# A change to a kernel

A Trainium2 kernel in raw Bass. Each change is traced through the code before it is run; then its result is given, and at the end why.

## The inputs

From the reference program:

~~~python
kernel_name = 'mk_macaron_d1_jaxref_r8_3e8491'
~~~

The reference program's inputs, by name, type and shape:

~~~text
L0_attn_x: float32 [8, 256, 256]
L0_attn_wq_idx: float32 [256, 2048]
L0_attn_wk_idx: float32 [256, 128]
L0_attn_w_iw: float32 [256, 16]
L0_attn_wq: float32 [256, 2048]
L0_attn_wk: float32 [256, 128]
L0_attn_wv: float32 [256, 128]
L0_attn_wo: float32 [2048, 256]
L0_ffn_gate_w: float32 [256, 8]
L0_ffn_w_gate: float32 [8, 256, 176]
L0_ffn_w_up: float32 [8, 256, 176]
L0_ffn_w_down: float32 [8, 176, 256]
L0_ffn_sw_gate: float32 [256, 352]
L0_ffn_sw_up: float32 [256, 352]
L0_ffn_sw_down: float32 [352, 256]
~~~

## The kernel

This version passes the check below. Parts that the changes do not touch are left out, as marked.

~~~python
import numpy as np
import concourse.bass as bass
import concourse.mybir as mybir
from collections import Counter
from contextlib import ExitStack
T = 2048
D = 256
DW = D + 2
NG = 4
GT = 512
NH = 16
NE = 8
HE = 176
NT = 39
# ... lines 15 to 29 left out
def order():
    def bring(*names):
        return [("bring", q) for q in names]
# ... lines 33 to 155 left out
    def fill3(s, late):
# ... lines 157 to 160 left out
        elif (s, late) == (1, 1):
            yield from split("act", "dve", ("wqi", 6)) + bring(("sm", 2), ("wo", 0))
        elif (s, late) == (2, 0):
            yield ("gain", 0, 1, 1)
        elif (s, late) == (2, 1):
            yield from split("act", "dve", ("wqi", 7))
        elif (s, late) == (3, 1):
            yield from split("act", "dve", ("sm", 2), ("wo", 0)) + [("gain", 0, 3, 0)]
# ... lines 169 to 175 stand in the diff
            if h == when:
                yield from split("act", "dve", name)
        for name, (when, _) in coming.items():
            if h == when:
                yield from bring(name)
    pieces = [("wq", 3), ("wo", 1), ("wq", 4), ("wo", 2), ("wq", 5), ("wo", 3), ("wq", 6), ("wo", 4), ("wq", 7), ("wo", 5),
# ... lines 182 to 205 left out
    def drip(k):
        out = left[:k]
        del left[:k]
        return out
    nextq = [0]
    def ahead_to(U):
        while nextq[0] <= min(U, 63):
# ... lines 213 to 219 stand in the diff
        yield ("l", 1, h)
        if h % 2:
            yield from drip(1)
        if h == 14:
# ... lines 224 to 233 stand in the diff
        rest = lambda g, p: [(p, "m1", 4 * g, 4, 4 * g)]
        half = lambda g, i: [("half", "m1", g, i, 1 + i)]
        first, second, third = [], [], []
        for i, U0 in enumerate((20, 21, 35, 37, 51, 52)):
# ... lines 238 to 282 left out
    for U in range(64):
        g, u = divmod(U, 16)
        gi, hi = divmod(U + 34, 16)
# ... lines 286 to 289 left out
        if U in (1, 2):
            first.append(("stats", "a", 10 + 2 * U, 2, 10 + 2 * U))
        elif U in (4, 6):
# ... lines 293 to 301 left out
        if u == 15 and g + 1 < NG:
            yield ("project", 1, g + 1)
        if u == 14 and g < 2:
            yield ("flip", "q", g + 1, 3, 4)
        if U == 13:
            yield ("flip", "a", 3, 3, 4)
# ... lines 308 to 319 stand in the diff
                yield from [("l", gi, 1), ("qi", gi, 2)]
            else:
                yield ("l", gi, hi)
        if 0 < u < 14 and U < 32 or u == 15 or U in (32, 33, 49):
            yield from ahead_to(U + 2 if U < 33 else U + 3)
        yield ("scale", U)
        if U < 32 and u < 13 and u != 1 and (u == 3 or u % 4 != 3):
# ... lines 327 to 332 stand in the diff
        yield from ahead_to(U + 2 if U < 32 else U + 3)
        if idx and u == 0:
            yield ("l", gi, 2)
        if U < len(pieces):
            yield from high(pieces[U])
# ... lines 338 to 340 left out
        if U in (8, 9):
# ... lines 342 to 387 left out
    yield from (st for st in shared(1, [3], fill6, 1) if st != ("tm", 1, 3, 0))
# ... lines 389 to 391 left out
def slot(key, g):
    return {"m0": (0, 2, 1, 3), "a": (0, 1, 1, 1), "q": (0, 0, 0, 1), "m1": (4, 5, 0, 1)}[key][g]
def turned(which, g):
    return "q" if which and g in (1, 2) else "a"
# ... lines 396 to 398 left out
def banks(st):
    kind = st[0]
    if kind == "flip":
        return st[3:5]
    if kind == "half":
        return (st[4],)
    if kind in ("logits", "untwist"):
        return (st[3],)
    if kind == "count":
        return (st[3],)
    if kind == "offs":
        return (st[2],)
    if kind in ("gu", "gv"):
        c = task(st)
        return ((2 + c % 2,) if kind == "gv" else (c % 2,) if st[1:] in APART else (c % 2, 2 + c % 2))
    if kind in ("turn_x", "hidden", "turn_g", "sink"):
        return ({"turn_x": 0, "hidden": 2, "turn_g": 4, "sink": 6}[kind] + st[2] % 2,)
    if kind == "project":
        return ((3 if st[2] < 3 else 0, 0 if st[2] < 2 else 5)[st[1]],)
    if kind == "q":
        return (5 if st[1] < 3 else 0,)
    if kind == "qi":
# ... lines 421 to 429 stand in the diff
    return ()
def tally(stages):
    n, at, whole = Counter(), {}, {}
    for st in stages:
        at[st] = dict(n)
        kind = st[0]
# ... lines 436 to 438 left out
        if kind in ("split", "hi"):
            n["hi", st[2]] += 1
        if kind in ("split", "lo"):
            n["lo", st[3 if kind == "split" else 2]] += 1
        if kind in ("flip", "half"):
# ... lines 444 to 448 left out
        if kind in ("deposit", "sum"):
# ... lines 450 to 461 left out
    def wait_ge(self, sem, value):
        if value > self.had.get(sem.name, 0):
            self.e.wait_ge(sem, value)
            self.had[sem.name] = value
def macaron_kernel(nc, x, cst_in, row_in, gw_in, wsh_in, wex_in, wqi_in, ws_in, wiw_in, wq_in, wo_in, out):
# ... lines 467 to 477 left out
    with ctx:
        def sb(name, shape, dt=f32, stack=ctx):
            return stack.enter_context(nc.sbuf_tensor(name, shape, dt))
        def dram(name, shape, dt=f32):
            return nc.dram_tensor(name, shape, dt, kind="Internal").ap()
# ... lines 483 to 489 left out
        def f(ap):
            return ap.bitcast(f32)
        X = sb("X", [128, 16, D])
        with ExitStack() as fs:
            XN23 = sb("XN23", [128, 2, 4, DW], f32, fs)
        with ExitStack() as fs:
            RAW = sb("RAW", [128, 31232], f32, fs)
        RT = sb("RT", [128, 7168], f32r)
        RR = sb("RR", [128, 24064], f32r)
        R1 = RR[:, 0:21504]
        RAWT, RAWR = RAW[:, 0:7168], RAW[:, 7168:31232]
        stage = sb("stage", [128, 2, 768])
        xn = sb("xn", [128, 4, DW])
        xh = sb("xh", [128, 2, 2, GT], f32r)
        xl = sb("xl", [128, 2, 2, GT], f32r)
        ident = sb("ident", [128, 128])
        onesb = sb("onesb", [128, 128], bf16)
        upperb = sb("upperb", [128, 128], bf16)
        SEL = sb("SEL", [128, 16, NE], bf16)
        TOT = sb("TOT", [128, 4, NE], bf16)
        XI = sb("XI", [128, 2, 16], u32)
        IDX = sb("IDX", [128, 8], u32)
        TAGS = sb("TAGS", [128, 2, 16, 2])
        W2 = TAGS[:, :, :, 0]
        gws = sb("gws", [128, 2, 2 * NE], f32r)
        wiws = sb("wiws", [128, 2, 2 * NH], f32r)
        PA = sb("PA", [128, 2816])
        ROW = sb("ROW", [128, 120])
        st6 = sb("st", [128, 16, 6])
        mv = sb("mv", [128, 16, 2])
        nt = sb("nt", [128, 16, 4])
        PS = [ctx.enter_context(nc.psum_tensor(f"ps{i}", [128, 512], f32)) for i in range(8)]
        XG = [dram(f"xg{n}", [SPARE + 128, DW]) for n in range(2)]
        YR = [dram(f"yr{n}", [2 * T + 128 * NT, D]) for n in range(2)]
        KEPT = dram("kept", [NE, 128, BLOCK])
# ... lines 525 to 537 left out
        LG, O1, O2, EX, MS, T1, T2, m1, m2, k1, m1x, ts8, CUT, OC, CF, NUM, BE, IB, BS, gw, wiw, upper = small.values()
# ... lines 539 to 541 left out
        class Work:
            def __init__(self, FA, RA):
                F = lambda o, *shape: carve(FA, o, shape)
# ... lines 545 to 554 left out
        with ExitStack() as fs:
            A = lambda name, shape, dt=f32: sb(name, shape, dt, fs)
            SP = A("SP", [128, 2, 2, 384])
            W = [PA[:, 2048:2816], A("W", [128, 768])]
# ... lines 559 to 561 left out
            QIH = R1[:, 18944:19200].rearrange("p (b n) -> p b n", b=2)
            QIL = R1[:, 19200:19456].rearrange("p (b n) -> p b n", b=2)
            QH = R1[:, 19456:20480].rearrange("p (r b n) -> p r b n", r=4, b=2)
            QL = R1[:, 20480:21504].rearrange("p (r b n) -> p r b n", r=4, b=2)
# ... lines 566 to 572 stand in the diff
            with ExitStack() as gs:
                KIH, KIL = sb("KIH", [128, GT], f32r, gs), sb("KIL", [128, GT], f32r, gs)
                IW = sb("IW", [128, 4, NH], f32, gs)
            with ExitStack() as gs:
                K2 = sb("K2", [128, 4, DW], f32, gs)
            I, IM = PA[:, 0:768], PA[:, 768:1536]
            KIF, QIF = carve(PA, 1536, (2, 128)), carve(PA, 1792, (2, 128))
        with ExitStack() as fs:
            FA = sb("FA", [128, 4362], f32, fs)
            M1 = Work(FA, sb("RA", [128, 3072], f32r, fs))
        MOE = [M0, M1]
        BLANK = [stage[:].rearrange("p a b -> p (a b)")[:, 512:512 + DW], stage[:, 0, 0:DW]]
        IDLE = stage[:, 1, 2:256].bitcast(bf16)
        LT = [stage[0:2 * NE, 0, 0:GT], stage[0:2 * NE, 1, 256:256 + GT]]
# ... lines 587 to 592 stand in the diff
        SLOTS = [(xh[:, k], xl[:, k]) for k in range(2)]
        SLOTS += [(carve(a_, o, (2, GT)), carve(a_, o + 1024, (2, GT)))
                  for a_, o in ((RT, 2064), (RT, 4112), (RT, 4608), (RR, 21504))]
        names = ["x0", "x1", "x2", "x3", "ident", "upper", "gw", "iwl", "row", "full0", "full1", *(f"raw{i}" for i in range(19)), "hi_act", "hi_pool", "lifted",
                 "eps", "var", "mean", "offset", "spread", "rooted", "padded",
                 "lo_dve", "lo_pool", "ones", "upperb", "blank", "rstd", "xn_dve", "xn_act", "xt", "xh",
                 "ghi", "gates", "warm", "turnable", "gate", "selected", "cnt", "xi", "cntr", "offc", "offp", "off", "shifted", "expd", "raised", "idx",
# ... lines 600 to 606 stand in the diff
        S = {q: ctx.enter_context(nc.semaphore(f"s_{q}")) for q in names}
        block = ctx.enter_context(nc.Block())
        def weight(name):
            what, k = name[0], name[-1]
            if what == "sm":
                return ws_in[:, 256 * k:256 * k + 256], 256, (RR[:, 23552:24064] if k == 2 else
                                                              RT[:, 6144 + 512 * k:6656 + 512 * k])
            if what in ("sh", "dn"):
                return wsh_in[k], 768, (RR, RT)[name[1]][:, 1536 * k:1536 * k + 1536]
            if what == "ex":
                _, n, e, p = name
                w, o = (704, 0) if p == 0 else (512, 704)
                a = PLACES[n][e] + 2 * o
                return wex_in[e][:, o:o + w], w, RR[:, a:a + 2 * w]
            if what == "wqi":
                return wqi_in[k], 512, (RR[:, 15360 + 1024 * k:16384 + 1024 * k] if k > 5 else
                                        RT[:, 1024 * k:1024 * k + 1024])
            src, arena = {"wq": (wq_in, R1), "wo": (wo_in, R1[:, 8192:16384])}[what]
            return src[k], 512, arena[:, 1024 * k:1024 * k + 1024]
# ... lines 626 to 628 left out
        for st in stages:
            if st[0] == "bring" and st[1][0] not in ("sh", "ex"):
                k = 1 if st[1] in (("wo", 5), ("wo", 6), ("wo", 7)) else len(landed) % 2
                landed[st[1]] = (k, used[k] + 1, held.get(k))
                used[k] += 1
                held[k] = st[1]
        def plain_parts(n, g):
# ... lines 636 to 641 stand in the diff
                raw = room(("sh", 0, name[2]), 768)[:, cols]
                return dst[:, 0:768][:, cols], dst[:, 768:1536][:, cols], raw
            return dst[:, 0:w], dst[:, w:2 * w], room(name, w)
        def hi_of(name):
            eng, value = upper_of[name]
            return S["hi_" + eng], value
        def lo_of(name):
            eng, value = stored[name]
            return S["lo_" + eng], value
# ... lines 651 to 658 left out
        def settled(lane, m, g):
            num = min(8 * BATCHES[m][[g in q for q in BATCHES[m]].index(True)][-1] + 8 + NE - 1, NT)
            for k in range(4):
                lane.wait_ge(S[f"yst{k}"], 16 * (m * len(range(k, NT, 4)) + len(range(k, num, 4))))
        def own(name):
            return name[2] if name[0] in ("sh", "dn") else 3 + 2 * name[2] + name[3]
        def room(name, w):
            if name[0] == "sh":
                o = 1536 * name[2] + 768
                return (RAWR, RAWT)[name[1]][:, o:o + 768]
            if name[0] == "ex":
                _, n, e, p = name
                o = PLACES[n][e] + (1408 if p else 0) + w
                return RAWR[:, o:o + w]
            return SHELF[landed[name][0]][:, 0:w]
# ... lines 674 to 680 left out
        for st in stages:
# ... lines 682 to 690 left out
        for st in stages:
# ... lines 692 to 698 left out
        def drained(st, bank):
            return S[f"bank{bank}"], at[st].get(("bank", bank), 0) + 1
# ... lines 701 to 715 left out
        def _(e):
# ... lines 717 to 724 left out
            def plain(o, a, c, start=True, stop=True):
                return e.matmul(o, a, c, start=start, stop=stop, skip_group_check=True)
            def split_x(w, o, h, key, g):
                H, L = SLOTS[slot(key, g)]
                return [(w[:, o + 128 * dc:o + 128 * dc + 128], w[:, h + o + 128 * dc:h + o + 128 * dc + 128],
                         H[:, dc, :], L[:, dc, :]) for dc in range(2)]
            def narrow(bank, key, g, w, k):
                H, L = SLOTS[slot(key, g)]
                for i in range(4):
                    o, tok = 2 * k * i, slice(128 * i, 128 * i + 128)
                    for dc in range(2):
                        plain(PS[bank][:, o:o + 2 * k], H[:, dc, tok], w[:, dc, :], dc == 0, False)
                        ins = plain(PS[bank][:, o:o + k], L[:, dc, tok], w[:, dc, 0:k], False, dc == 1)
                return ins
# ... lines 739 to 742 left out
            for st in stages:
                kind, a, n = st[0], st[1:], at[st]
                def free(bank):
                    t.wait_ge(S[f"bank{bank}"], n.get(("bank", bank), 0))
                    t.wait_ge(S["xres"], n.get(("emptied", bank), 0))
                if kind in ("flip", "half"):
# ... lines 749 to 752 left out
                    src = NORMED[buffer(key, g)]
# ... lines 754 to 763 left out
                elif kind == "logits" and a[0] == 0:
# ... lines 765 to 767 left out
                    H, L = SLOTS[slot("m0", g)]
# ... lines 769 to 854 left out
                elif kind == "hidden":
# ... lines 856 to 868 left out
                    for dc in range(2):
                        H, L = (v[:, j % 3, 128 * dc:128 * dc + 128] for v in (MOE[m].XTH, MOE[m].XTL))
# ... lines 871 to 874 left out
                elif kind == "turn_g":
                    m, j = a
                    t.wait_ge(*drained(("hidden", m, j), 2 + j % 2))
# ... lines 878 to 883 left out
                elif kind == "sink":
                    m, j = a
                    t.wait_ge(*drained(("turn_g", m, j), 4 + j % 2))
                    if j == 0 and m == 0:
                        for x_ in range(NE):
                            t.wait_ge(*lo_of(("ex", 0, x_, 1)))
# ... lines 890 to 892 left out
                    H, L = MOE[m].GTH[:, j % 2, :], MOE[m].GTL[:, j % 2, :]
# ... lines 894 to 897 left out
                    ins.then_inc(S["sink"], 1)
                elif kind == "project":
# ... lines 900 to 903 left out
                    t.wait_ge(*lo_of(("sm", which)))
                    w = weight(("sm", which))[2]
                    H, L = SLOTS[slot(key, g)]
                    bank = banks(st)[0]
                    free(bank)
# ... lines 909 to 938 stand in the diff
                    bank = banks(st)[0]
                    key = turned(kind == "q", g)
                    for done in x_split(key, g):
                        t.wait_ge(*done)
                    t.wait_ge(*lo_of(("wqi" if kind == "qi" else "wq", h // 2)))
                    free(bank)
                    three(PS[bank][:, :], split_x(w, o, 512, key, g)).then_inc(S["qip" if kind == "qi" else "qp"], 1)
                elif kind == "l":
                    g, h = a
                    bank = banks(("qi", g, h))[0]
                    t.wait_ge(S["kf"], at["project", 0, g].get("project", 0) + 1)
                    t.wait_ge(*drained(("project", 0, g), banks(("project", 0, g))[0]))
                    t.wait_ge(S["qif"], 16 * g + h + 1)
                    t.wait_ge(*drained(("qi", g, h), bank))
                    F, H, L = (QF[:, h % 4], QH[:, h % 4], QL[:, h % 4]) if g < 2 else (QIF, QIH, QIL)
                    for b in range(2):
                        free(1 + b)
                        products(1 + b, b, F, H, L, KIF, KIH, KIL).then_inc(S["lgp"], 1)
                elif kind == "scores":
# ... lines 958 to 960 left out
                    t.wait_ge(S["kf"], at["project", 1, g]["project"] + 1)
                    t.wait_ge(*drained(("project", 1, g), banks(("project", 1, g))[0]))
                    for i in range(2):
                        h = 2 * j + i
                        t.wait_ge(S["qf"], 16 * g + h + 1)
                        t.wait_ge(*drained(("q", 16 * g + h), banks(("q", 16 * g + h))[0]))
                        free(1 + i)
                        products(1 + i, b, QF[:, h % 4], QH[:, h % 4], QL[:, h % 4], KF, KH, KL).then_inc(S["sc"], 1)
                elif kind == "flip_p":
# ... lines 970 to 972 left out
                    for i in range(2):
                        free(3 + i)
                        for z in range(3):
                            ins = e.transpose(PS[3 + i][:, 128 * z:128 * z + 128],
                                              SP[:, k, i, 128 * z:128 * z + 128], ident[:])
                        ins.then_inc(S["pt"], 1)
                elif kind == "pv":
# ... lines 980 to 986 stand in the diff
                    o2 = PS[5][:, :].rearrange("p (h n) -> p h n", h=2)
                    three(o2[:, :, :], [(VH[:, 2 * b, :], VL[:, 2 * b, :], PTH[:, :, 0:256], PTL[:, :, 0:256])],
                          True, False)
                    three(o2[:, :, 128:256], [(VH[:, 2 * b + 1, :], VL[:, 2 * b + 1, :], PTH[:, :, 256:384],
                                               PTL[:, :, 256:384])], False, True).then_inc(S["ov"], 1)
                elif kind == "wo":
# ... lines 993 to 996 left out
                    t.wait_ge(*drained(("pv", U), 5))
                    if j == 0:
                        free(bank)
                    for i in range(2):
                        h = 2 * j + i
                        t.wait_ge(*lo_of(("wo", h // 2)))
# ... lines 1003 to 1013 left out
        def _(e):
            t = Lane(e)
            def copy(o, i):
                return e.activation(o, i, ACT.Copy)
            for st in stages:
                kind, a, n = st[0], st[1:], at[st]
                if kind in ("flip", "half"):
                    key, g = a[0:2]
                    t.wait_ge(*x_unread(key, g))
                    for i, (dc, bank) in enumerate(enumerate(a[2:4]) if kind == "flip" else [a[2:4]]):
                        t.wait_ge(S["xt"], n.get("turned", 0) + 1 + i)
                        copy(SLOTS[slot(key, g)][0][:, dc, :], PS[bank][:, :]).then_inc(S["xh"], 1)
                elif kind == "logits" and a[0] == 0:
# ... lines 1027 to 1029 left out
                    copy(LT[g % 2], PS[bank][0:2 * NE, :]).then_inc(S[f"bank{bank}"], 1)
                elif kind == "gates":
                    t.wait_ge(S["gw"], 16)
                    copy(gws[:, :, 0:NE], gw).then_inc(S["ghi"], 1)
                    t.wait_ge(S["iwl"], 16)
                    copy(wiws[:, :, 0:NH], wiw).then_inc(S["ghi"], 1)
                elif kind == "centre" and a[3] == "act":
                    key, g, o, _, from_, num = a
                    t.wait_ge(S["rstd"], n["moments"])
# ... lines 1039 to 1044 stand in the diff
                    elif (key, g) == ("m1", 1):
                        t.wait_ge(S["lgp"], 128)
                        t.wait_ge(S["acc"], 256)
                    elif (key, g) == ("m1", 2):
                        t.wait_ge(S["bias"], 16)
                    elif (key, g) == ("m1", 3):
                        t.wait_ge(S["y"], 64)
                    for i in range(from_, from_ + num):
                        ins = e.activation(NORMED[buffer(key, g)][:, i, 0:D], X[:, 4 * g + i, :], ACT.Identity,
                                           bias=nt[:, o + i, 2:3], scale=nt[:, o + i, 3:4])
                    ins.then_inc(S["xn_act"], 1)
                elif kind in ("split", "hi") and a[1] == "act":
# ... lines 1057 to 1062 left out
                    elif name[0] in ("wqi", "sm") or name == ("wo", 0):
                        t.wait_ge(S["sink"], NT)
                    high, _, raw = halves_of(name)
                    copy(high, raw).then_inc(S["hi_act"], 1)
                elif kind == "lift":
                    _, w, dst = weight(a[0])
                    t.wait_ge(*lo_of(a[0]))
                    copy(dst[64:128, 256:512], f(dst[64:128, 768:1024])).then_inc(S["lifted"], 1)
# ... lines 1071 to 1073 left out
                elif kind == "root":
# ... lines 1075 to 1077 left out
                    e.activation(nt[:, o:o + num, 1], mv[:, o:o + num, 1], ACT.Sqrt, bias=EPSC).then_inc(S["rooted"], 1)
# ... lines 1079 to 1088 left out
                elif kind == "squares":
                    g = a[0]
                    t.wait_ge(S["offset"], 1)
                    for i in range(4):
                        ins = e.activation(M0.XS[i][:, 0:D], X[:, 4 * g + i, :], ACT.Square, scale=1.0 / 16,
                                           bias=nt[:, 4 * g + i, 2:3], accum_out=mv[:, 4 * g + i, 1:2])
# ... lines 1095 to 1118 left out
                elif kind == "turn_x":
# ... lines 1120 to 1125 left out
                    copy(MOE[m].XTH[:, j % 3, :], PS[j % 2][:, 0:256]).then_inc(S["xth"], 1)
# ... lines 1127 to 1134 left out
                elif kind == "turn_g":
# ... lines 1136 to 1138 left out
                    t.wait_ge(S["sink"], c - 1)
                    copy(MOE[m].GTH[:, j % 2, :], PS[4 + j % 2][:, 0:256]).then_inc(S["gth"], 1)
                elif kind == "sink" and (a[1] % 2 == 0 or a[0] == 1 and a[1] >= 26):
                    m, j = a
                    t.wait_ge(S["sink"], NT * m + j + 1)
                    t.wait_ge(S[f"yst{j % 4}"], 16 * (stores(m, j) - 1))
                    copy(MOE[m].YS[:, j % 4, :], PS[6 + j % 2][:, 0:256]).then_inc(S[f"bank{6 + j % 2}"], 1)
                elif kind == "attention":
# ... lines 1147 to 1149 left out
                    for k in range(4):
                        t.wait_ge(S[f"yst{k}"], 16 * len(range(k, NT, 4)))
# ... lines 1152 to 1154 left out
                elif kind == "project":
# ... lines 1156 to 1158 left out
                    t.wait_ge(S["kproj"], c + 1)
                    t.wait_ge(S["lgp"], 2 * n.get("l", 0) if which == 0 else 0)
                    t.wait_ge(S["sc"], 2 * n.get("scores", 0) if which == 1 else 0)
                    bank = banks(st)[0]
# ... lines 1163 to 1176 stand in the diff
                        c = 16 * g + h
                        t.wait_ge(S["qip"], c + 1)
                        if g < 2:
                            F, H = QF[:, h % 4], QH[:, h % 4]
                            t.wait_ge(S["lgp"], 2 * (c - 3))
                        else:
                            F, H = QIF, QIH
                            t.wait_ge(S["lgp"], 2 * c)
                    else:
                        c = a[0]
                        h = c % 16
                        F, H = QF[:, h % 4], QH[:, h % 4]
                        t.wait_ge(S["qp"], c + 1)
                        t.wait_ge(S["lgp"], 58 + 2 * h if c < 4 else 0)
                        t.wait_ge(S["sc"], 4 * ((c - 4) // 2) + 3 + c % 2 if c >= 4 else 0)
                    p2 = PS[banks(st)[0]][:, :].rearrange("p (b z n) -> p b z n", b=2, z=2)
                    copy(F, p2[:, :, 0, :]).then_inc(S["qif" if kind == "qi" else "qf"], 1)
                    copy(H, p2[:, :, 1, :]).then_inc(S["qih" if kind == "qi" else "qh"], 1)
                elif kind == "l":
                    c = n.get("l", 0)
# ... lines 1197 to 1204 stand in the diff
                    k = U % 2
                    for i in range(2):
                        t.wait_ge(*drained(st, 1 + i))
                        for z in range(2):
                            w, o = 128 * (z + 1), 128 * z
                            ins = e.activation(SP[:, k, i, o:o + w], SP[:, k, i, o:o + w], ACT.Exp, scale=-1.0,
                                               bias=NB[:, k, 2 * i + z:2 * i + z + 1],
                                               accum_out=SM[:, k, 2 * i + z:2 * i + z + 1])
                    ins.then_inc(S["exp"], 1)
                elif kind == "flip_p":
                    U = a[0]
                    for i in range(2):
                        t.wait_ge(S["pt"], 2 * U + i + 1)
                        t.wait_ge(S["ov"], U)
                        copy(PTH[:, i, :], PS[3 + i][:, 0:384]).then_inc(S["pth"], 1)
                elif kind == "pv":
                    U = a[0]
                    t.wait_ge(S["ov"], U + 1)
                    t.wait_ge(S["y"], U)
                    copy(OH, PS[5][:, :]).then_inc(S["oh"], 1)
        @block.vector
        def _(e):
# ... lines 1227 to 1229 left out
            def then(ins):
                own[0] += 1
                ins.then_inc(S["dve"], 1)
                return own[0]
            def after(value):
                t.wait_ge(S["dve"], value)
            def tt(o, p, q, alu):
                return e.tensor_tensor(o, p, q, alu)
            def ts(o, i, p, q, o1, o2=ALU.bypass):
                return e.tensor_scalar(o, i, p, q, o1, o2) if q is not None else e.tensor_scalar(o, i, p, None, o1)
            for st in stages:
# ... lines 1241 to 1309 left out
                elif kind == "centre" and a[3] == "dve":
                    key, g, o, _, from_, num = a
                    t.wait_ge(S["rstd"], n["moments"])
                    t.wait_ge(S["xt"], n.get(("flipped", buffer(key, g)), 0))
# ... lines 1314 to 1320 left out
                    ins.then_inc(S["xn_dve"], 1)
                elif kind in ("split", "lo") and a[-1] == "dve":
                    name = a[0]
                    t.wait_ge(*hi_of(name))
                    if name[0] == "dn":
                        t.wait_ge(S["down"], PLAIN)
                    high, low, raw = halves_of(name)
                    tt(low, raw, f(high), ALU.subtract).then_inc(S["lo_dve"], 1)
                elif kind in ("flip", "half"):
                    key, g = a[0:2]
                    H, L = SLOTS[slot(key, g)]
                    for i, (dc, bank) in enumerate(enumerate(a[2:4]) if kind == "flip" else [a[2:4]]):
                        t.wait_ge(S["xh"], n.get("turned", 0) + 1 + i)
                        tt(L[:, dc, :], PS[bank][:, :], f(H[:, dc, :]), ALU.subtract).then_inc(S[f"bank{bank}"], 1)
                elif kind == "untwist":
# ... lines 1336 to 1338 left out
                    two = PS[bank][:, 0:128].rearrange("p (t k e) -> p t k e", k=2, e=NE)
# ... lines 1340 to 1342 left out
                    tt(LG[:, r, :], LG[:, r, :], two[:, :, 1, :], ALU.add).then_inc(S[f"bank{bank}"], 1)
                elif kind == "logits" and a[0] == 1:
                    m, g, bank = a
                    t.wait_ge(S["gate"], n.get("logits", 0) + 1)
                    t.wait_ge(S["lgp"], 128)
                    t.wait_ge(S["bias"], 16)
                    t.wait_ge(S["weights"], 2)
                    two = PS[bank][:, 0:64].rearrange("p (t k e) -> p t k e", k=2, e=NE)
# ... lines 1351 to 1353 left out
                    tt(LG[:, 4 * g:4 * g + 4, :], LG[:, 4 * g:4 * g + 4, :], two[:, :, 1, :], ALU.add).then_inc(
                        S[f"bank{bank}"], 1)
                elif kind in ("pick", "sel"):
# ... lines 1357 to 1362 left out
                    for g in groups:
                        b = LOGITS[m, g]
                        t.wait_ge(*drained(b, b[3]))
# ... lines 1366 to 1555 left out
                elif kind == "turn_g":
                    m, j = a
                    bank = 4 + j % 2
                    t.wait_ge(S["gth"], NT * m + j + 1)
                    tt(MOE[m].GTL[:, j % 2, :], PS[bank][:, 0:256], f(MOE[m].GTH[:, j % 2, :]),
                       ALU.subtract).then_inc(S[f"bank{bank}"], 1)
                elif kind == "sink" and a[1] % 2 == 1 and not (a[0] == 1 and a[1] >= 26):
                    m, j = a
                    t.wait_ge(S["sink"], NT * m + j + 1)
                    t.wait_ge(S[f"yst{j % 4}"], 16 * (stores(m, j) - 1))
                    e.tensor_copy(MOE[m].YS[:, j % 4, :], PS[7][:, 0:256]).then_inc(S["bank7"], 1)
                elif kind == "sum":
# ... lines 1568 to 1573 left out
                    tt(xs, xs, BACK[k][:, rows[0]:rows[-1] + 1, :], ALU.add).then_inc(S["xres"], 1)
                    for i in rows:
                        wrote[4 * g + i] = n["xres"] + 1
                elif kind == "attention":
                    t.wait_ge(S["down"], n["down"])
                    t.wait_ge(S["kept"], 16 * NE)
                    t.wait_ge(S["gth"], NT)
                    for k in range(4):
                        t.wait_ge(S[f"yst{k}"], 16 * len(range(k, NT, 4)))
# ... lines 1583 to 1585 left out
                elif kind == "project":
                    which, g = a
                    c = n.get("project", 0)
                    XH, XL = ((KIH, KIL), (KH, KL))[which]
# ... lines 1590 to 1615 stand in the diff
                        H, L = (QH[:, h % 4], QL[:, h % 4]) if g < 2 else (QIH, QIL)
                        t.wait_ge(S["qih"], 16 * g + h + 1)
                    else:
                        H, L = QH[:, a[0] % 4], QL[:, a[0] % 4]
                        t.wait_ge(S["qh"], a[0] + 1)
                    bank = banks(st)[0]
                    p2 = PS[bank][:, :].rearrange("p (b z n) -> p b z n", b=2, z=2)
                    tt(L, p2[:, :, 1, :], f(H), ALU.subtract).then_inc(S[f"bank{bank}"], 1)
                elif kind == "l":
                    g, h = a
                    c = n.get("l", 0)
                    for b in range(2):
                        t.wait_ge(S[f"bank{1 + b}"], n.get(("bank", 1 + b), 0) + 1)
                        for z in range(2):
                            i = 2 * b + z
# ... lines 1631 to 1637 stand in the diff
                                t.wait_ge(S["acc"], 4 * c - 4 + i + 1)
                                ins = e.scalar_tensor_tensor(Is, r, iw, Is, ALU.mult, ALU.add)
                            ins.then_inc(S["acc"], 1)
                elif kind in ("best", "mask"):
                    g, b, r = a
                    two = [(i, I[:, o:o + w], IM[:, o:o + w], W[g % 2][:, o:o + w])
                           for i, (bb, h, o, w) in enumerate(TILES) if bb == b]
                    if kind == "best":
                        t.wait_ge(S["causal"], 4 * g + 2 * b + 2)
                        if r:
                            after(found)
                        elif g >= 2:
                            for i in range(2):
                                t.wait_ge(*drained(("scores", 16 * g - 17), 1 + i))
# ... lines 1652 to 1656 left out
                    else:
# ... lines 1658 to 1663 left out
                        after(c)
                        for i, Is, Ms, Ws in two:
                            ts(Ws, Ws, NEG, None, ALU.mult).then_inc(S["bias"], 1)
                elif kind == "scores":
# ... lines 1668 to 1673 stand in the diff
                        t.wait_ge(S["exp"], U - 1)
                        t.wait_ge(S["bias"], 4 * g + 2 * b + 2)
                        for z in range(2):
                            w, o = 128 * (z + 1), 128 * z
# ... lines 1678 to 1688 left out
                elif kind == "flip_p":
                    U = a[0]
                    for i in range(2):
                        t.wait_ge(S["pth"], 2 * U + i + 1)
                        tt(PTL[:, i, :], PS[3 + i][:, 0:384], f(PTH[:, i, :]), ALU.subtract).then_inc(
                            S[f"bank{3 + i}"], 1)
                elif kind == "pv":
                    U = a[0]
                    t.wait_ge(S["oh"], U + 1)
                    tt(OL, PS[5][:, :], f(OH), ALU.subtract).then_inc(S["bank5"], 1)
                elif kind == "wo" and a[0] % 16 >= 14:
# ... lines 1700 to 1704 left out
                    tt(xs, xs, y, ALU.add).then_inc(S["xres"], 1)
# ... lines 1706 to 1710 left out
            def then(ins):
                own[0] += 1
                ins.then_inc(S["pool"], 1)
                t.wait_ge(S["pool"], own[0])
# ... lines 1715 to 1805 left out
        def _(e):
# ... lines 1807 to 1816 left out
            for st in stages:
                kind, a, n = st[0], st[1:], at[st]
                if kind == "load":
                    dst, src, sem = loads[a[0]]
                    e.dma_start(dst, src).then_inc(S[sem], 16)
                elif kind == "bring":
                    name = a[0]
                    src, w, _ = weight(name)
                    if name[0] in ("sh", "ex"):
                        if name[1]:
                            t.wait_ge(S["qip"], 64)
                    elif landed[name][2]:
                        t.wait_ge(*lo_of(landed[name][2]))
                    else:
                        t.wait_ge(S["gate"], NG)
                    e.dma_start(room(name, w), src).then_inc(arrived(name)[0], 16)
                elif kind == "keep":
                    x_ = a[0]
                    for p in range(2):
                        t.wait_ge(*lo_of(("ex", 0, x_, p)))
                    t.wait_ge(S["lifted"], x_ + 1)
                    e.dma_start(KEPT[x_], f(RR[:, PLACES[0][x_]:PLACES[0][x_] + BLOCK])).then_inc(S["kept"], 16)
                elif kind == "refill":
                    x_ = a[0]
# ... lines 1841 to 1846 stand in the diff
                    rows = XG[1][128 * CLEAR * k:128 * (CLEAR * k + num), :].rearrange("(k p) d -> p k d", p=128)
                    e.dma_start(rows, BLANK[1].rearrange("p (o d) -> p o d", o=1).to_broadcast([128, num, DW])).then_inc(
                        S["zf"], 16)
# ... lines 1850 to 1853 left out
                elif kind == "tail":
                    m = a[0]
                    c = LAST[m]
                    t.wait_ge(*drained(c, c[3]))
# ... lines 1858 to 1860 left out
                elif kind == "fetch":
# ... lines 1862 to 1866 left out
                    t.wait_ge(*drained(OFFS[m], OFFS[m][2]))
                    if j >= NX:
                        t.wait_ge(S["tx"], NT * m + j - NX + 1)
                        t.wait_ge(S["idx"], NT * m + j - NX + 1)
                        t.wait_ge(*drained(("hidden", m, j - NX), 2 + (j - NX) % 2))
# ... lines 1872 to 1878 left out
                elif kind == "read":
# ... lines 1880 to 1885 left out
                    t.wait_ge(S["idx"], NT * (m + 1))
# ... lines 1887 to 1951 left out
~~~

## The check

Each version is built for the chip and then run in the instruction-level simulator with its race detector on. The run must end, and the outputs must be finite and agree with the reference within bounds. A version can fail by a data race, a semaphore race, a deadlock, NaN or inf, wrong values, a read of memory that it has not written, or a refusal by the build. The simulator fills memory that was never written with NaN and refuses most reads of bytes that still belong to an earlier tile.

## Change 1, to the kernel above

~~~diff
--- before.py
+++ after.py
@@ -169,7 +169,7 @@
     yield from (st for st in shared(0, [2], fill3, 2) if st != ("tm", 0, 2, 0))
     yield from [("gain", 0, 2, 0), ("gain", 0, 3, 1), ("gain", 0, 2, 1)]
     yield ("attention",)
-    yield from [("project", 0, 0), ("iw", 0), ("qi", 0, 0)]
+    yield from [("iws",), ("project", 0, 0), ("vw", 0), ("qi", 0, 0)]
     coming = {("wq", 0): (1, 3), ("wq", 1): (4, 6), ("wq", 2): (7, 9)}
     def halve(h):
         for name, (_, when) in coming.items():
@@ -213,7 +213,7 @@
             yield ("q", nextq[0])
             nextq[0] += 1
     yield from begin_topk(0)
-    yield from [("project", 0, 1), ("iw", 1), ("qi", 1, 0)]
+    yield from [("project", 0, 1), ("vw", 1), ("vkeep", 1), ("qi", 1, 0)]
     for h in range(NH):
         if h + 1 < NH:
             yield ("qi", 1, h + 1)
@@ -224,10 +224,10 @@
             yield ("flip", "a", 2, 3, 4)
     yield ("project", 1, 0)
     yield from ahead_to(0)
-    yield from drip(1) + [("project", 0, 2), ("iw", 2), ("qi", 2, 0)] + drip(1)
+    yield from drip(1) + [("project", 0, 2), ("vw", 2), ("vkeep", 2), ("qi", 2, 0)] + drip(1)
     yield from ahead_to(1)
     yield from begin_topk(1)
-    yield from [("values", 0), ("l", 2, 0), ("qi", 2, 1)] + bring(pieces[0])
+    yield from [("l", 2, 0), ("qi", 2, 1)] + bring(pieces[0])
     later = scatters(1, 0, 1)[:8] + [None, None] + scatters(1, 0, 1)[8:]
     def prepare(U):
         stats = lambda g, i: [("stats", "m1", 4 * g + 2 * i, 2, 4 * g + 2 * i)]
@@ -308,12 +308,12 @@
         if U >= 3:
             yield ("wo", U - 3)
         if u == 1 and U > 1:
-            yield from [("pv", U - 2), ("values", g)]
+            yield from [("pv", U - 2), ("vback", g, 1)]
         if U == 0:
             yield from ahead_to(2)
         if idx:
             if u == 14:
-                yield from [("project", 0, gi), ("iw", gi)]
+                yield from [("project", 0, gi), ("vw", gi), ("vkeep", gi)]
             elif u == 15:
                 yield ("l", gi, 0)
             elif u == 0:
@@ -327,6 +327,8 @@
             yield from drip(1)
         if U >= 2 and u != 1:
             yield ("pv", U - 2)
+            if u == 0:
+                yield ("vback", g, 0)
         yield from second
         if U:
             yield ("flip_p", U - 1)
@@ -421,9 +423,9 @@
         return ((0, 5)[st[2] % 2] if st[1] < 2 else 5 if st[1:] in ((2, 4), (3, 0), (3, 4)) else 0,)
     if kind in ("l", "scores"):
         return (1, 2)
-    if kind == "iw":
-        return (1,)
-    if kind in ("values", "flip_p"):
+    if kind == "vw":
+        return (4, 1, 2, 3)
+    if kind == "flip_p":
         return (3, 4)
     if kind == "pv":
         return (5,)
@@ -566,7 +568,8 @@
             QF = A("QF", [128, 4, 2, 128])
             KF = A("KF", [128, 2, 128])
             KH, KL = A("KH", [128, GT], f32r), A("KL", [128, GT], f32r)
-            VH, VL = A("VH", [128, 4, 128], f32r), A("VL", [128, 4, 128], f32r)
+            V = A("V", [128, 2, 4, 128], f32r)
+            VH, VL = V[:, 0], V[:, 1]
             M8 = A("M8", [128, 4, 8])
             NB, SM, RC = (A(q, [128, 2, 4]) for q in ("NB", "SM", "RC"))
             R = A("R", [128, 2, 384])
@@ -587,6 +590,11 @@
         SHELF = [stage[:, 0, 0:512], stage[:, 1, 256:768]]
         NORMED = [XN, xn, XN23[:, 0], XN23[:, 1], carve(stage[:].rearrange("p a b -> p (a b)"), 0, (4, D)),
                   K2, carve(FA, 0, (4, DW))]
+        VW = RR[:, 23488:24064].rearrange("p (c l n) -> p c l n", c=2, l=2)
+        VD = [dram(f"vd{g}", [128, 1024]) for g in range(1, NG)]
+        PARKED = [SP[:].rearrange("p a b n -> p (a b n)")[:, 0:1024]]
+        PARKED += [xn[:].rearrange("p a b -> p (a b)")[:, 0:1024]] * 2
+        VHOME = [V] + [v.bitcast(f32r).rearrange("p (l t n) -> p l t n", l=2, t=4) for v in PARKED]
         BACK = [XN[:, :, 0:D], xn[:, :, 0:D]]
         BACK += [carve(a_, o, (4, D)) for a_, o in ((RAWT, 4608), (RAWT, 5632), (RAWR, 21504), (RAWR, 22528),
                                                     (RAWR, 0), (RAWR, 1024))]
@@ -600,7 +608,7 @@
                  "weights", "marked", "kept", *(f"sct{g}" for g in range(4)), "zf",
                  "gu", "gh",
                  "gl", "down", "xres", "tx", "xth", "hid", "sil", "tg", "gth", "sink", "kproj", "kf", "kh", "val",
-                 "vr", "vh", "vl", "iwp", "qip", "qif", "qih", "lgp", "relu", "acc", "causal", "bias", "qp", "qf", "qh",
+                 "vr", "vh", "vl", "vs", "vin0", "vin1", "iwv", "iwset", "qip", "qif", "qih", "lgp", "relu", "acc", "causal", "bias", "qp", "qf", "qh",
                  "sc", "exp", "rc", "scaled", "pt", "pth", "ov", "oh", "y", "dve", "pool",
                  *(f"bank{k}" for k in range(8)), *(f"xs{k}" for k in range(NX)), *(f"yst{k}" for k in range(4)),
                  *(f"back{k}" for k in range(8)), *(f"gain{g}" for g in range(4)), *(f"out{g}" for g in range(4))]
@@ -636,6 +644,9 @@
             return n == 0 and g != 2
         PLAIN = sum(3 for g in range(NG) if plain_parts(0, g))
         def halves_of(name):
+            if name == ("sm", 2):
+                raw = room(name, 256).rearrange("p (c n) -> p c n", c=2)
+                return VW[:, :, 0, 0:128], VW[:, :, 1, 0:128], raw
             _, w, dst = weight(name)
             if name[0] in ("sh", "dn") and name[1] == 0:
                 cols = slice(0, 512) if name[0] == "sh" else slice(512, 768)
@@ -909,30 +920,20 @@
                     pairs = [(w[:, 128 * dc:128 * dc + 128], w[:, 256 + 128 * dc:384 + 128 * dc],
                               H[:, dc, :], L[:, dc, :]) for dc in range(2)]
                     three(PS[bank][:, :], pairs).then_inc(S["kproj"], 1)
-                elif kind == "values":
-                    g = a[0]
-                    t.wait_ge(*lo_of(("sm", 2)))
-                    w = weight(("sm", 2))[2].rearrange("p (l n) -> p l n", l=2)
-                    for c in range(4):
-                        bank = 3 + c // 2
-                        if c % 2 == 0:
-                            free(bank)
-                        o = PS[bank][:, 256 * (c % 2):256 * (c % 2) + 256]
-                        i = 0
-                        for dc in range(2):
-                            wv = w[:, :, 128 * dc:128 * dc + 128]
-                            for s_ in SLOTS[slot(turned(1, g), g)]:
-                                ins = plain(o, s_[:, dc, 128 * c:128 * c + 128], wv, i == 0, i == 3)
-                                i += 1
-                        if c % 2:
-                            ins.then_inc(S["val"], 1)
-                elif kind == "iw":
+                elif kind == "vw":
                     g = a[0]
                     for done in x_split("a", g):
                         t.wait_ge(*done)
-                    t.wait_ge(S["gates"], 2)
-                    free(1)
-                    narrow(1, "a", g, wiws, NH).then_inc(S["iwp"], 1)
+                    t.wait_ge(*lo_of(("sm", 2)))
+                    t.wait_ge(S["iwset"], 1)
+                    H, L = SLOTS[slot("a", g)]
+                    for c, bank in enumerate(banks(st)):
+                        free(bank)
+                        tok = slice(128 * c, 128 * c + 128)
+                        for dc in range(2):
+                            plain(PS[bank][:, 0:288], H[:, dc, tok], VW[:, dc].rearrange("p l n -> p (l n)"), dc == 0, False)
+                            ins = plain(PS[bank][:, 0:144], L[:, dc, tok], VW[:, dc, 0, :], False, dc == 1)
+                        ins.then_inc(S["val"], 1)
                 elif kind in ("qi", "q"):
                     g, h = a if kind == "qi" else divmod(a[0], 16)
                     w, o = weight(("wqi" if kind == "qi" else "wq", h // 2))[2], 256 * (h % 2)
@@ -980,7 +981,8 @@
                     U = a[0]
                     g, u = divmod(U, 16)
                     b = u % 2
-                    t.wait_ge(S["vl"], 2 * g + 2)
+                    t.wait_ge(S["vl"], 2)
+                    t.wait_ge(S[f"vin{b}"], 16 * g)
                     t.wait_ge(*drained(("flip_p", U), 3))
                     t.wait_ge(*drained(("flip_p", U), 4))
                     free(5)
@@ -1039,6 +1041,9 @@
                     t.wait_ge(S["xt"], n.get(("flipped", buffer(key, g)), 0))
                     if key == "a":
                         t.wait_ge(S["sct1"], 128)
+                        t.wait_ge(S["vs"], 32 if g == 3 else 0)
+                    elif (key, g) == ("m1", 0):
+                        t.wait_ge(S["vs"], 48)
                     elif key == "q":
                         t.wait_ge(S["lo_pool"], n[("lo", "pool")])
                         t.wait_ge(S["lo_dve"], n[("lo", "dve")])
@@ -1163,14 +1168,18 @@
                     p2 = PS[bank][:, :].rearrange("p (b n) -> p b n", b=2)
                     copy(XF[:, :, :], p2[:, :, 0:128]).then_inc(S["kf"], 1)
                     copy(XH[:, :], PS[bank][:, :]).then_inc(S["kh"], 1)
-                elif kind == "values":
-                    c = n.get("values", 0)
-                    for z in range(2):
-                        t.wait_ge(S["val"], 2 * c + z + 1)
-                        t.wait_ge(S["acc"], 4 * n["l"])
-                        t.wait_ge(S["vl"], 2 * c + z)
-                        src = PS[3 + z][:, :].rearrange("p (t l n) -> p t l n", t=2, l=2)
-                        copy(R[:, 0, 0:256].rearrange("p (t n) -> p t n", t=2), src[:, :, 1, :]).then_inc(S["vr"], 1)
+                elif kind == "iws":
+                    t.wait_ge(S["sink"], NT)
+                    t.wait_ge(S["gates"], 2)
+                    copy(VW[:, :, :, 128:144], f(wiws).rearrange("p c (l n) -> p c l n", l=2)).then_inc(S["iwset"], 1)
+                elif kind == "vw":
+                    c = n.get("vw", 0)
+                    t.wait_ge(S["acc"], 4 * n.get("l", 0))
+                    t.wait_ge(S["vl"], 2 * c)
+                    for i, bank in enumerate(banks(st)):
+                        t.wait_ge(S["val"], 4 * c + i + 1)
+                        o = 144 * (i % 2)
+                        copy(R[:, i // 2, o:o + 144], PS[bank][:, 144:288]).then_inc(S["vr"], 1)
                 elif kind in ("qi", "q"):
                     if kind == "qi":
                         g, h = a
@@ -1197,8 +1206,8 @@
                     for b in range(2):
                         t.wait_ge(S["lgp"], 2 * c + b + 1)
                         t.wait_ge(S["acc"], 4 * c - 2 + 2 * b)
-                        if b == 0:
-                            t.wait_ge(S["vl"], 2 * n.get("values", 0))
+                        t.wait_ge(S["vl"], 2 * n["vw"])
+                        t.wait_ge(S["iwv"], 2 * n["vw"])
                         e.activation(R[:, b, :], PS[1 + b][:, 0:384], ACT.Relu).then_inc(S[f"bank{1 + b}"], 1)
                 elif kind == "scores":
                     U = a[0]
@@ -1590,26 +1599,27 @@
                     t.wait_ge(S["kh"], c + 1)
                     bank = banks(st)[0]
                     tt(XL[:, :], PS[bank][:, :], f(XH[:, :]), ALU.subtract).then_inc(S[f"bank{bank}"], 1)
-                elif kind == "values":
-                    c = n.get("values", 0)
+                elif kind == "vw":
+                    g = a[0]
+                    c = n.get("vw", 0)
+                    home = VHOME[g]
                     for z in range(2):
-                        src = PS[3 + z][:, :].rearrange("p (t l n) -> p t l n", t=2, l=2)
-                        rv = R[:, 0, 0:256].rearrange("p (t n) -> p t n", t=2)
-                        t.wait_ge(S["vr"], 2 * c + z + 1)
-                        tt(rv, rv, src[:, :, 0, :], ALU.add).then_inc(S[f"bank{3 + z}"], 1)
-                        t.wait_ge(S[f"bank{3 + z}"], n.get(("bank", 3 + z), 0) + 1)
-                        t.wait_ge(S["ov"], n.get("pv", 0))
-                        e.tensor_copy(VH[:, 2 * z:2 * z + 2, :], rv).then_inc(S["vh"], 1)
+                        rv = R[:, z, 0:288].rearrange("p (t n) -> p t n", t=2)
+                        for k in range(2):
+                            bank = banks(st)[2 * z + k]
+                            t.wait_ge(S["vr"], 4 * c + 2 * z + k + 1)
+                            tt(rv[:, k, :], rv[:, k, :], PS[bank][:, 0:144], ALU.add).then_inc(S[f"bank{bank}"], 1)
+                        for bank in banks(st)[2 * z:2 * z + 2]:
+                            t.wait_ge(*drained(st, bank))
+                        if g >= 2:
+                            t.wait_ge(S["xt"], n["flipped", 1])
+                            t.wait_ge(S["vs"], 16 * (g - 1))
+                        e.tensor_copy(home[:, 0, 2 * z:2 * z + 2, :], rv[:, :, 0:128]).then_inc(S["vh"], 1)
+                        t.wait_ge(S["acc"], 4 * n.get("l", 0))
+                        e.tensor_copy(IW[:, 2 * z:2 * z + 2, :], rv[:, :, 128:144]).then_inc(S["iwv"], 1)
                         t.wait_ge(S["vh"], 2 * c + z + 1)
-                        tt(VL[:, 2 * z:2 * z + 2, :], rv, f(VH[:, 2 * z:2 * z + 2, :]),
+                        tt(home[:, 1, 2 * z:2 * z + 2, :], rv[:, :, 0:128], f(home[:, 0, 2 * z:2 * z + 2, :]),
                            ALU.subtract).then_inc(S["vl"], 1)
-                elif kind == "iw":
-                    t.wait_ge(S["iwp"], n.get("iw", 0) + 1)
-                    t.wait_ge(S["acc"], 4 * n.get("l", 0))
-                    two = PS[1][:, 0:128].rearrange("p (t k e) -> p t k e", k=2, e=NH)
-                    c = then(e.tensor_copy(IW[:], two[:, :, 0, :]))
-                    after(c)
-                    tt(IW[:], IW[:], two[:, :, 1, :], ALU.add).then_inc(S["bank1"], 1)
                 elif kind in ("qi", "q"):
                     if kind == "qi":
                         g, h = a
@@ -1631,7 +1641,7 @@
                             o, w = 384 * b + 128 * z, 128 * (z + 1)
                             r, Is, iw = R[:, b, 128 * z:128 * z + w], I[:, o:o + w], IW[:, i, h:h + 1]
                             if h == 0:
-                                t.wait_ge(*drained(("iw", g), 1))
+                                t.wait_ge(S["iwv"], 2 * g + 2)
                                 t.wait_ge(S["causal"], 4 * g)
                                 ins = ts(Is, r, iw, None, ALU.mult)
                             else:
@@ -1668,6 +1678,7 @@
                     U = a[0]
                     g, u = divmod(U, 16)
                     b, k = u % 2, U % 2
+                    t.wait_ge(S["vs"], 16)
                     for i in range(2):
                         t.wait_ge(S["sc"], 2 * U + i + 1)
                         t.wait_ge(S["pt"], 2 * U - 2)
@@ -1841,6 +1852,17 @@
                     t.wait_ge(S["kept"], 16 * NE)
                     t.wait_ge(*((S["qp"], 64) if x_ < 3 else (S["y"], 64)))
                     e.dma_start(f(RR[:, PLACES[1][x_]:PLACES[1][x_] + BLOCK]), KEPT[x_]).then_inc(S[f"raw{3 + 2 * x_}"], 16)
+                elif kind == "vkeep":
+                    g = a[0]
+                    t.wait_ge(S["vl"], 2 * g + 2)
+                    e.dma_start(VD[g - 1], PARKED[g - 1]).then_inc(S["vs"], 16)
+                elif kind == "vback":
+                    g, b = a
+                    t.wait_ge(S["vs"], 16 * g)
+                    t.wait_ge(S["ov"], 16 * g - 1 + b)
+                    e.dma_start(f(V[:, :, 2 * b:2 * b + 2, :]),
+                                VD[g - 1].rearrange("p (l t n) -> p l t n", l=2, t=4)[:, :, 2 * b:2 * b + 2, :]).then_inc(
+                        S[f"vin{b}"], 16)
                 elif kind == "clear":
                     t.wait_ge(S["blank"], 2)
                     k, num = a[0], min(CLEAR, SPARE // 128 + 1 - CLEAR * a[0])
~~~

### Trace

1. The diff in order:
 - Stage list: `iw` and `values` go. `iws`, `vw`, `vkeep` and `vback` come.
 - `banks`: `vw` takes (4, 1, 2, 3), where `iw` took 1 and `values` 3 and 4.
 - Memory: `V` [128,2,4,128] replaces `VH`/`VL` as separate tensors. `VW = RR[:, 23488:24064]`, DRAM `VD`, views `PARKED` over `SP` and `xn`, and `VHOME` are added.
 - Semaphores `vs`, `vin0`, `vin1`, `iwv` and `iwset` are added, and `iwp` goes.
 - `halves_of(("sm", 2))` now points into `VW`.
 - TensorE: one `vw` stage. `pv` waits on `vl` 2 and `vin{b}`.
 - ScalarE: `centre` gets `vs` waits. `iws` and `vw` copies go into `VW` and `R`. `l` waits on `vl` and `iwv`.
 - VectorE: `vw` adds in `R`, then writes home and `IW`. `l` waits on `iwv`, `scores` on `vs`.
 - DMA queue: `vkeep` and `vback`.

2. Shapes of `vw`. `VW` is 2 x 2 x 144 = 576 columns, and 24064 - 23488 = 576. The H product has 288 output columns and the L product 144, both under 512. Columns 0:144 hold hi.H + hi.L and 144:288 hold lo.H. ScalarE copies 144:288 into `R`, and VectorE adds 0:144. `R[:, z, 0:288]` as (2, 144) fits in 384. These shapes are consistent.

3. PSUM for `vw`. The first product in each bank has start `dc == 0`, which is True only once. The Trainium skill's PSUM page says that start clears written bits over the bank and that later products accumulate. The L product touches 0:144, which the first product has already written. ScalarE's read of bank 4 follows `val` 4c+1, and VectorE's add follows `vr` 4c+1. The bank increment on the add releases the bank. No collision appears here.

4. `val` values. For c=0, TensorE increments 1..4 and ScalarE waits for 1, 2, 3, 4. For c=3 the values are 13..16. `vr` runs the same way. `vh`, `vl` and `iwv` get two each per stage: g=0 gives 2, g=3 gives 8. `l` waits `iwv` 2g+2, which matches.

5. Is `R` free when ScalarE rewrites it? It waits `acc` 4*n["l"], so readers in `l` have ended, and `vl` 2c, so earlier subtractions have ended. The copy to `IW` is issued on VectorE before the subtraction that increments `vl`, so it too has ended its read of `R` when `vl` 2c is reached. `l` waits on both `vl` and `iwv`, and each later `vw` on ScalarE comes after `l` stages. Closed.

6. Parking. `SP` has 1536 columns, of which 1024 are used, and `xn` has 1032, of which 1024 are used. g=1 writes `SP`, `vkeep` waits `vl` 4, and `vs` goes to 16. `scores` on VectorE waits `vs` 16 before it writes `SP`. g=2 waits `vs` 16, g=3 waits `vs` 32. A single DMA is in flight on `vs` at each such point, because VectorE gates the next store by the full count. Closed.

7. `vback`. For g=1, b=0, it waits `vs` 16 and `ov` 16, so every `pv` of group 0 up to U=15 is done. The last use of half 0 is U=14, at `ov` 15, and `16g - 1 + b` = 15 for b=0. For b=1 it is 16, after U=15. `pv` U=16 waits `vin0` 16, and U=17 waits `vin1` 16. For g=3 the values are 47 and 48, with `vin` 48. In stage order `vback` g,0 follows `pv` U-2 = 14, and `vback` g,1 follows `pv` 15. Both come before `pv` 16 and 17. No circular wait shows.

8. Who else owns columns 23488:24064 of `RR`? The old weight for `("sm", 2)` was `RR[:, 23552:24064]`, so the new view starts 64 columns earlier. Slot 5 is `(RR, 21504)`: H is 21504:22528 and L is 22528:23552. It serves `m1` group 1. Its `centre` waits `lgp` 128 and `acc` 256, i.e. all 64 `l` stages. Every `vw` precedes the `l` stages of its group, so slot 5 is filled after the last read of `VW`. That owner closes.

9. The second owner is `wqi`. The line is `RR[:, 15360 + 1024 * k:16384 + 1024 * k] if k > 5`. For k=6 this is 21504:22528. For k=7 it is 22528:23552, since 15360 + 7168 = 22528. With w = 512, the high part is 22528:23040 and the low part 23040:23552. `VW` begins at 23488, so columns 23488:23552 belong both to the low part of `("wqi", 7)` and to `VW[:, 0, 0, 0:64]`. Neither `weight` nor the size of `RR` is changed by the diff.

10. Are the lifetimes disjoint? `fill3` yields the split of `("wqi", 7)` at (2, 1) and the split of `("sm", 2)` at (3, 1), both before `attention`. The low part of `wqi` 7 is read in `qi` for heads 14 and 15 of all four groups. `VW` is read by `vw` of g = 0, 1, 2, 3. So `vw` 0, `qi` 0,15, `vw` 1, `qi` 1,15 and so on interleave, and both contents are needed throughout. No order lets both hold.

11. Which read is spoiled? In the printed stage order the high copy of `("sm", 2)` is the later writer. For head 15, o = 256 and `split_x` takes low weights at 512 + 256 + 128*dc. For dc=1 that is 896:1024, and the overlap is 960:1024. Output rows 64:128 of head 15's index query get a term from the value weights' high part instead of the small low residue. High weights are full size, so the error is of the size of the query itself and not a rounding error.

12. Does it matter downstream? Head 15 enters `I` through `scalar_tensor_tensor` with `IW`. `best` and `mask` choose keys from `I`, so changed scores change the chosen set and the attention output. All values stay finite.

13. Would a race come first? The read of `wqi` 7 on TensorE comes after `vw` 0, which waits `lo_of(("sm", 2))`, so it is ordered after the overwriting copy. The two writes are VectorE's low part of `wqi` 7 and ScalarE's high copy of `sm` 2. The waits of that copy are its arrival and `sink` NT. The stages between (2, 1) and (3, 1) lie mostly in omitted lines. They may well order the two writes, but that cannot be shown here.

14. Weighing. The clobbered weight is certain on every schedule, since two live weights share 64 columns. An unordered pair of writes is possible but depends on omitted stages. Deadlock, space and unwritten reads found no support. The forecast is finite but wrong index scores and outputs, with a data race as second choice.

Verdict before the run: it gives wrong values (chance of passing: 4 in 100).

### Result

The version failed with a data race.

~~~text
RaceCondition: Single-core race (core 0)
WRITE(RR) without proper synchronization with prior op WRITE(RR) which is DVE instruction #399, but this WRITE is only synchronized with DVE instructions through #397.
Prior Instruction I-14307 : DVE TensorTensor wait:S[s_hi_act]>=27 out=[dt.float32r@RR_set+23040:[[24064, 128], [1, 512]]] in=[dt.float32@stage_set+1024:[[1536, 128], [1, 512]], dt.float32@RR_set+22528:[[24064, 128], [1, 512]]] op=AluOpType.subtract  update:S[s_lo_dve]++1
Current Instruction I-11194 : ACT Activation wait:S[s_full0]>=96 out=[dt.float32r@RR_set+23488:[[24064, 128], [288, 2], [1, 128]]] in=[dt.float32@stage_set:[[1536, 128], [1, 256]], 0, 1, 0] func=ActivationFunctionType.Copy  update:S[s_hi_act]++1
~~~

## Trying a fix

Step 9 found this overlap, and step 13 named its two writers. I-14307 is VectorE's low part of ("wqi", 7), RR 23040:23552. I-11194 is ScalarE's high copy of ("sm", 2), starting at 23488. The repair must give both lifetimes disjoint columns, without assuming spare room beyond RR.

~~~diff
--- before.py
+++ after.py
@@ -170,5 +170,5 @@
     yield from [("gain", 0, 2, 0), ("gain", 0, 3, 1), ("gain", 0, 2, 1)]
     yield ("attention",)
-    yield from [("iws",), ("project", 0, 0), ("vw", 0), ("qi", 0, 0)]
+    yield from [("project", 0, 0), ("vw", 0), ("qi", 0, 0)]
     coming = {("wq", 0): (1, 3), ("wq", 1): (4, 6), ("wq", 2): (7, 9)}
     def halve(h):
@@ -591,5 +591,5 @@
         NORMED = [XN, xn, XN23[:, 0], XN23[:, 1], carve(stage[:].rearrange("p a b -> p (a b)"), 0, (4, D)),
                   K2, carve(FA, 0, (4, DW))]
-        VW = RR[:, 23488:24064].rearrange("p (c l n) -> p c l n", c=2, l=2)
+        VW = RR[:, 23552:24064].rearrange("p (l n) -> p l n", l=2)
         VD = [dram(f"vd{g}", [128, 1024]) for g in range(1, NG)]
         PARKED = [SP[:].rearrange("p a b n -> p (a b n)")[:, 0:1024]]
@@ -609,5 +609,5 @@
                  "gu", "gh",
                  "gl", "down", "xres", "tx", "xth", "hid", "sil", "tg", "gth", "sink", "kproj", "kf", "kh", "val",
-                 "vr", "vh", "vl", "vs", "vin0", "vin1", "iwv", "iwset", "qip", "qif", "qih", "lgp", "relu", "acc", "causal", "bias", "qp", "qf", "qh",
+                 "vr", "vh", "vl", "vs", "vin0", "vin1", "iwv", "qip", "qif", "qih", "lgp", "relu", "acc", "causal", "bias", "qp", "qf", "qh",
                  "sc", "exp", "rc", "scaled", "pt", "pth", "ov", "oh", "y", "dve", "pool",
                  *(f"bank{k}" for k in range(8)), *(f"xs{k}" for k in range(NX)), *(f"yst{k}" for k in range(4)),
@@ -645,7 +645,4 @@
         PLAIN = sum(3 for g in range(NG) if plain_parts(0, g))
         def halves_of(name):
-            if name == ("sm", 2):
-                raw = room(name, 256).rearrange("p (c n) -> p c n", c=2)
-                return VW[:, :, 0, 0:128], VW[:, :, 1, 0:128], raw
             _, w, dst = weight(name)
             if name[0] in ("sh", "dn") and name[1] == 0:
@@ -926,5 +923,5 @@
                         t.wait_ge(*done)
                     t.wait_ge(*lo_of(("sm", 2)))
-                    t.wait_ge(S["iwset"], 1)
+                    t.wait_ge(S["gates"], 2)
                     H, L = SLOTS[slot("a", g)]
                     for c, bank in enumerate(banks(st)):
@@ -932,6 +929,11 @@
                         tok = slice(128 * c, 128 * c + 128)
                         for dc in range(2):
-                            plain(PS[bank][:, 0:288], H[:, dc, tok], VW[:, dc].rearrange("p l n -> p (l n)"), dc == 0, False)
-                            ins = plain(PS[bank][:, 0:144], L[:, dc, tok], VW[:, dc, 0, :], False, dc == 1)
+                            o = PS[bank][:, 0:288].rearrange("p (l n) -> p l n", l=2)
+                            wv = VW[:, :, 128 * dc:128 * dc + 128]
+                            wi = wiws[:, dc, :].rearrange("p (l n) -> p l n", l=2)
+                            plain(o[:, :, 0:128], H[:, dc, tok], wv, dc == 0, False)
+                            plain(o[:, :, 128:144], H[:, dc, tok], wi, False, False)
+                            plain(PS[bank][:, 0:128], L[:, dc, tok], wv[:, 0, :], False, dc == 1)
+                            ins = plain(PS[bank][:, 128:144], L[:, dc, tok], wi[:, 0, :], False, dc == 1)
                         ins.then_inc(S["val"], 1)
                 elif kind in ("qi", "q"):
@@ -1169,8 +1171,4 @@
                     copy(XF[:, :, :], p2[:, :, 0:128]).then_inc(S["kf"], 1)
                     copy(XH[:, :], PS[bank][:, :]).then_inc(S["kh"], 1)
-                elif kind == "iws":
-                    t.wait_ge(S["sink"], NT)
-                    t.wait_ge(S["gates"], 2)
-                    copy(VW[:, :, :, 128:144], f(wiws).rearrange("p c (l n) -> p c l n", l=2)).then_inc(S["iwset"], 1)
                 elif kind == "vw":
                     c = n.get("vw", 0)
~~~

VW returns to the 512 columns 23552:24064, clear of wqi 7, and the index weights are read from wiws, which has its own storage. Both products still share each bank's columns 0:288, so R and the parking are unchanged. The single start clears the bank's bits, and the first index product then overwrites columns 128:144 and 272:288. The remaining risk is a second fault behind the first, in parking, a tally in omitted lines, or bank order. Chance of passing: 66 in 100.

The patched version passed the check.

The pass confirms that `VW` at 23552:24064 with `wiws` read in place clears the race and keeps values right; it was not run on a chip. The patch cures the fault and adds no wait beyond the old `gates` one. It gives up the joined weight operand and the `iws` copy: each bank now takes eight products where the change had four. No hunk was tested alone.

## Why change 1 failed

The deciding rule: writes of the same SBUF bytes by ScalarE and VectorE must be ordered, as the race message shows, while their writes of disjoint SBUF bytes need no order. Before the change, `("wqi", 7)` ended at 23552, exactly where `("sm", 2)` began, so the lines needed none.

A chip would be harmed too. By the code, both weights are live over all four groups, so either write order spoils one of them (not run).

The trace in hindsight. Steps 9 to 11 found the overlap and counted it rightly. Step 13 went wrong: the stages between the two writes "may well order the two writes, but that cannot be shown here". It named the copy's arrival wait but did not follow it back to the load.

The printed code shows most of that chain. `landed` alternates two shelves, and `bring` waits `lo_of(landed[name][2])`, the shelf's previous holder only. With the load of `sm` 2 issued behind the split of `wqi` 6, that holder is likely `wqi` 6, and `wqi` 7 sits on the other shelf. The `sink` NT wait in ScalarE's split branch concerns TensorE. Nothing printed makes ScalarE wait on `lo_dve` for `wqi` 7 before that copy, so the race deserved first place. Step 14 ranked the certain wrong values above it, though the checker stops at the second write, before any `qi` reads the weight.

Step 7 also misstates the first wait: `16 * g - 1 + b` is 15 for g = 1, b = 0, not 16, as its next sentences say.

To carry over. When a view of a shared arena is moved or widened, intersect its new range with every neighbour's. If both contents are needed at the same time, no order helps and the ranges must be disjoint. Otherwise, for each overlap of two writers, follow the later writer's waits back, through its load as well, to see whether they reach the earlier writer's increment or anything ordered after that write.
